# A change to a kernel

A Trainium2 kernel in raw Bass. Each change is traced through the code before it is run; then its result is given, and at the end why.

## The inputs

From the reference program:

~~~python
kernel_name = 'mk_early_fusion_d1_tok_img1024_r4_ef8edb'
~~~

The reference program's inputs, by name, type and shape:

~~~text
x: float32 [8, 3, 96, 96]
txt: float32 [8, 128, 256]
L0_tok_W: float32 [256, 768]
L0_tok_b: float32 [256]
L0_tok_pos_embd: float32 [1, 36, 256]
L0_attn_Wq: float32 [256, 256]
L0_attn_bq: float32 [256]
L0_attn_Wk: float32 [256, 256]
L0_attn_bk: float32 [256]
L0_attn_Wv: float32 [256, 256]
L0_attn_bv: float32 [256]
L0_attn_Wo: float32 [256, 256]
L0_attn_bo: float32 [256]
L0_attn_Wqs: float32 [3, 16]
L0_attn_bqs: float32 [3]
L0_attn_Wks: float32 [3, 16]
L0_attn_bks: float32 [3]
L0_attn_Wvs: float32 [3, 16]
L0_attn_bvs: float32 [3]
L0_attn_temp: float32 []
L0_ffn_Wg: float32 [256, 8]
L0_ffn_bg: float32 [8]
L0_ffn_W1: float32 [8, 256, 1024]
L0_ffn_b1: float32 [8, 1024]
L0_ffn_W2: float32 [8, 1024, 256]
L0_ffn_b2: float32 [8, 256]
~~~

## The kernel

This version passes the check below. Parts that the changes do not touch are left out, as marked.

~~~python
from contextlib import ExitStack
import numpy as np
import concourse.bass as bass
from concourse import mybir
F32 = mybir.dt.float32
F32R = mybir.dt.float32r
I32 = mybir.dt.int32
ACT = mybir.ActivationFunctionType
ALU = mybir.AluOpType
AX = mybir.AxisListType
B, NIMG, NTXT, D, H, HD = 8, 36, 128, 256, 16, 16
PATCH, CH, IMG = 16, 3, 96
PD = CH * PATCH * PATCH
T = NIMG + NTXT
C = T // 2
NBLK = 2 * B
NTOK = B * T
E, HID = 8, 1024
P = 128
SLOTS = 128
TILES = (NTOK - E) // SLOTS + E
G = 4
DC = D // P
KC = PD // P
HC = HID // P
EB = 3
EPS = 1e-5
CONST = {}
SMALL = {}
def _columns(table, *items):
    at = 0
    for name, width in items:
        table[name] = (at, at + width)
        at += width
    return at
CONST_W = _columns(CONST, ("ident", P), ("before", P), ("iota", P), ("sel", G * P), ("restart", P),
                   ("tile_start", 32), ("full", P), ("tokid", NBLK), ("backward", E))
SMALL_W = _columns(SMALL, ("bq", 2), ("bk", 2), ("bv", 2), ("bk_rows", G), ("bqs_rows", 1),
                   ("bks_rows", 1), ("bvs_rows", 1), ("temp", 1), ("b1", E * HC), ("wg", DC * E))
def host_constants():
    c = np.zeros((P, CONST_W), np.float32)
    def put(name, value):
        a, b = CONST[name]
        c[:value.shape[0], a:b] = value.reshape(value.shape[0], b - a)
    put("ident", np.eye(P, dtype=np.float32))
    put("before", np.triu(np.ones((P, P), np.float32), 1))
    put("iota", np.tile(np.arange(P, dtype=np.float32), (P, 1)))
# ... lines 48 to 57 left out
    put("tile_start", np.tile(SLOTS * np.arange(32, dtype=np.float32), (P, 1)))
# ... lines 59 to 61 left out
    put("backward", np.tile(E - np.arange(E, dtype=np.float32), (P, 1)))
    return c
def program(nc, patches, tok_wt, tok_b, pos3, txt, const, small, wq, wk, wv, wk_pad, wv_t, wo_t, wo_pad, mq, ma, mb,
            bo, bg, w1, w2, b2, out):
    x2_dram = nc.dram_tensor("normed_rows", [NTOK + 1, D], F32).ap()
    h2_dram = nc.dram_tensor("residual_rows", [NTOK + 1, D], F32).ap()
    out_rows = out.rearrange("b t d -> (b t) d")
    with ExitStack() as ctx:
        def sb(name, shape, dt=F32, scope=ctx):
            return scope.enter_context(nc.sbuf_tensor(name, shape, dt))
        def sem(name):
            return ctx.enter_context(nc.semaphore(name))
        bank = [ctx.enter_context(nc.psum_tensor(f"bank{i}", [P, 512], F32)) for i in range(8)]
# ... lines 75 to 99 left out
        with ExitStack() as at:
            wqh, wql = (sb(n, [P, DC, 512], F32R, at) for n in ("wqh", "wql"))
            wkh, wkl = (sb(n, [P, DC, 512], F32R, at) for n in ("wkh", "wkl"))
            wch, wcl = (sb(n, [P, DC, 2, P], F32R, at) for n in ("wch", "wcl"))
# ... lines 104 to 106 left out
            qbias = sb("qbias", [P, G], F32, at)
            cbias = sb("cbias", [P, 2], F32, at)
            obias = sb("obias", [C, D], F32, at)
            xhat = sb("xhat", [P, 2, D], F32, at)
            xth, xtl = (sb(n, [P, DC, T], F32R, at) for n in ("xth", "xtl"))
            crossa = sb("crossa", [P, T], F32, at)
            prod = sb("prod", [P, T], F32, at)
            prodh, prodl = (sb(n, [P, T], F32R, at) for n in ("prodh", "prodl"))
            qh, ql = (sb(n, [P, 2, G, T], F32R, at) for n in ("qh", "ql"))
            kh, kl = (sb(n, [P, G, T], F32R, at) for n in ("kh", "kl"))
            kbh, kbl = (sb(n, [P, 2, G, 4, T], F32R, at) for n in ("kbh", "kbl"))
            V = sb("V", [P, 2, 2, H, 32], F32, at)
            mx = sb("mx", [C, 8, 2, 2], F32, at)
            pr = sb("pr", [P, 4, 2, 2, T], F32, at)
            prt = sb("prt", [P, 4, 2, T], F32, at)
            den = sb("den", [P, T], F32, at)
            rden = sb("rden", [P, T], F32, at)
            AO = sb("AO", [P, G, T], F32, at)
# ... lines 125 to 138 left out
        earlier = sb("earlier", [C, E, NBLK])
# ... lines 140 to 162 left out
        Y = sb("Y", [P, D])
        def con(name, rows=P):
            a, b = CONST[name]
            return cst[0:rows, a:b]
        def smal(name):
            a, b = SMALL[name]
            return sml[:, a:b]
        ident = con("ident")
# ... lines 171 to 177 left out
        parts_hi, parts_done = sem("parts_hi"), sem("parts_done")
        xhat_ok = sem("xhat_ok")
        xt_ps, xth_ok, xtl_ok = sem("xt_ps"), sem("xth_ok"), sem("xtl_ok")
        cr_ps, cra_ok, prod_ok, prodh_ok, prods_ok = (sem(n) for n in ("cr_ps", "cra_ok", "prod_ok", "prodh_ok", "prods_ok"))
        q_ps, qh_ok, ql_ok = sem("q_ps"), sem("qh_ok"), sem("ql_ok")
        k_ps, kh_ok, kl_ok = sem("k_ps"), sem("kh_ok"), sem("kl_ok")
        v_ps, v_ok = sem("v_ps"), sem("v_ok")
        kb_ok = [sem("kb_ok0"), sem("kb_ok1")]
        s_ps, mx_ok, sub_ok, exp_ok = sem("s_ps"), sem("mx_ok"), sem("sub_ok"), sem("exp_ok")
        t_ps, prt_ok, pv_ps = sem("t_ps"), sem("prt_ok"), sem("pv_ps")
        den_ok, rden_ok, ao_ok = sem("den_ok"), sem("rden_ok"), sem("ao_ok")
# ... lines 189 to 197 left out
        NW = 11
        PARTS = [(0, 80), (80, C)]
        def first(b):
            return isinstance(b, int) and b == 0
        def few(b):
            return isinstance(b, int) and b < 2
        def kb_count(b, u):
            return 64 * (b - u) + 128
        block = ctx.enter_context(nc.Block())
        @block.sync
        def _(sp):
# ... lines 209 to 234 left out
            def k_blocks(pb, u):
                sp.wait_ge(kh_ok, 2 * pb + 2)
                for j in range(4):
                    sp.dma_start(kbh[32 * j:32 * j + 32, u, :, j, :].bitcast(F32),
                                 kh[32 * j:32 * j + 32, :, :].bitcast(F32)).then_inc(kb_ok[u], 16)
                sp.wait_ge(kl_ok, 2 * pb + 2)
                for j in range(4):
                    sp.dma_start(kbl[32 * j:32 * j + 32, u, :, j, :].bitcast(F32),
                                 kl[32 * j:32 * j + 32, :, :].bitcast(F32)).then_inc(kb_ok[u], 16)
            sp.wait_ge(pads_zero, 1)
            k_blocks(0, 0)
# ... lines 246 to 268 left out
        def _(pe):
# ... lines 270 to 296 left out
            last.then_inc(fold_ps, 1)
            def passes(out_ap, w_hi, w_lo, x_hi, x_lo, more=False):
                terms = [(w, x, d) for w, x in ((w_hi, x_hi), (w_lo, x_hi), (w_hi, x_lo)) for d in range(DC)]
                for n, (w, x, d) in enumerate(terms):
                    last = mm(out_ap, w(d), x(d), start=(n == 0), stop=(not more and n == len(terms) - 1))
                return last
            def turn_x(pb):
                pe.wait_ge(xhat_ok, pb + 1)
                if not first(pb):
                    pe.wait_ge(kl_ok, 2 * pb)
                for c in range(2):
                    for d in range(DC):
                        last = nc.tensor.transpose(bank[6][:, P * (2 * d + c):P * (2 * d + c) + P],
                                                   xhat[:, c, P * d:P * d + P], ident)
                last.then_inc(xt_ps, 1)
            def cross_operands(pb):
                pe.wait_ge(xtl_ok, pb + 1)
                if not first(pb):
                    pe.wait_ge(v_ok, pb)
                for x in range(2):
                    last = passes(bank[7][:, T * x:T * x + T], lambda d: wch[:, d, x, :], lambda d: wcl[:, d, x, :],
                                  lambda d: xth[:, d, :], lambda d: xtl[:, d, :])
                last.then_inc(cr_ps, 1)
            def out_projection(ob):
                pe.wait_ge(ao_ok, G * ob + G)
                for c in range(2):
                    for g in range(G):
                        last = mm(bank[6][0:C, D * c:D * c + D], AO[:, g, C * c:C * c + C], wo_s[:, g, :],
                                  start=(g == 0), stop=(g == G - 1))
                last.then_inc(o_ps, 1)
            def q_groups(pb, half):
                if half == 0:
                    pe.wait_ge(prod_ok, pb + 1)
                elif not few(pb):
                    pe.wait_ge(h_ok, pb - 1)
                for x in range(2):
                    g = 2 * half + x
                    last = passes(bank[7 - half][:, T * x:T * x + T], lambda d: wqh[:, d, P * g:P * g + P],
                                  lambda d: wql[:, d, P * g:P * g + P], lambda d: xth[:, d, :], lambda d: xtl[:, d, :])
                last.then_inc(q_ps, 1)
            def k_groups(pb, half):
                pe.wait_ge(ql_ok, 2 * pb + half + 1)
                if half == 0:
                    pe.wait_ge(prods_ok, pb + 1)
                for x in range(2):
                    g = 2 * half + x
                    o = bank[7 - half][:, T * x:T * x + T]
                    passes(o, lambda d: wkh[:, d, P * g:P * g + P], lambda d: wkl[:, d, P * g:P * g + P],
                           lambda d: xth[:, d, :], lambda d: xtl[:, d, :], more=True)
                    mm(o, sel_r[:, g, :], prodh[:, :], start=False, stop=False)
                    last = mm(o, sel_r[:, g, :], prodl[:, :], start=False, stop=True)
                last.then_inc(k_ps, 1)
            def v_rows(pb):
                pe.wait_ge(kl_ok, 2 * pb + 1)
                for c in range(2):
                    last = passes(bank[7][0:C, D * c:D * c + D], lambda d: xth[:, d, C * c:C * c + C],
                                  lambda d: xtl[:, d, C * c:C * c + C], lambda d: wvh[:, d, :], lambda d: wvl[:, d, :])
                last.then_inc(v_ps, 1)
            def piece(k, pb):
                if k == 0:
                    turn_x(pb)
                elif k == 1:
                    cross_operands(pb)
                elif k == 2:
                    if not few(pb):
                        out_projection(pb - 2)
                elif k in (3, 4):
                    q_groups(pb, k - 3)
                elif k in (5, 6):
                    k_groups(pb, k - 5)
                else:
                    v_rows(pb)
            def scores(b, u, p):
                if p == 0:
                    pe.wait_ge(kb_ok[u], kb_count(b, u))
                g, j = p // 2, 2 * (p % 2)
                for c in range(2):
                    if not (isinstance(b, int) and b == 0 and p == 0):
                        pe.wait_ge(sub_ok, 16 * b + 2 * p + c - 1)
                    for n, (q, kb) in enumerate(((qh, kbh), (ql, kbh), (qh, kbl))):
                        last = mm(bank[c][0:C, 0:2 * T], q[:, u, g, C * c:C * c + C], kb[:, u, g, j:j + 2, :],
                                  start=(n == 0), stop=(n == 2))
                    last.then_inc(s_ps, 1)
            def turn_probs(b, h):
                p = h // 2
                if h % 2 == 0:
                    pe.wait_ge(exp_ok, 8 * b + p + 1)
                if not (isinstance(b, int) and b == 0 and h < 2):
                    pe.wait_ge(prt_ok, 16 * b + h - 1)
                for k in range(2):
                    for c in range(2):
                        at_ = P * (2 * k + c)
                        last = nc.tensor.transpose(bank[2 + h % 2][0:C, at_:at_ + P],
                                                   pr[:, p % 4, c, h % 2, C * k:C * k + C], ident)
                last.then_inc(t_ps, 1)
            def weigh_values(b, u, h):
                g, j = h // 4, h % 4
                if h == 0:
                    pe.wait_ge(v_ok, b + 1)
                if j == 0 and not (isinstance(b, int) and b == 0 and g == 0):
                    pe.wait_ge(ao_ok, G * b + g)
                pe.wait_ge(prt_ok, 16 * b + h + 1)
                for k in range(2):
                    last = mm(bank[4][32 * j:32 * j + 32, 0:T], V[:, u, k, h, :], prt[:, h % 4, k, :],
                              start=(k == 0), stop=(k == 1))
                last.then_inc(pv_ps, 1)
            def batch(b, u, project=True):
                for s in range(11):
                    if s < 8:
                        scores(b, u, s)
                        if project:
                            piece(s, b + 1)
                        elif s == 2:
                            pe.wait_ge(kl_ok, 2 * B)
                            out_projection(b - 1)
                    if 2 <= s < 10:
                        turn_probs(b, 2 * (s - 2))
                        turn_probs(b, 2 * (s - 2) + 1)
                    if s >= 3:
                        weigh_values(b, u, 2 * (s - 3))
                        weigh_values(b, u, 2 * (s - 3) + 1)
            pe.wait_ge(parts_done, 1)
            pe.wait_ge(pads_zero, 1)
            for k in range(8):
# ... lines 421 to 426 left out
            pe.wait_ge(h_ok, B - 1)
            out_projection(B - 1)
            def turn_rows(q):
                pe.wait_ge(x2_ok, 2 * q + 2)
                if q >= 2:
                    pe.wait_ge(g_ok, q - 1)
                for x in range(2):
                    for d in range(DC):
                        n = 2 * x + d
                        last = nc.tensor.transpose(bank[q % 2][:, C * n:C * n + C], X2[:, 2 * q + x, P * d:P * d + P],
                                                   ident[0:C, 0:C])
                last.then_inc(g_ps, 1)
            def gate(q):
                pe.wait_ge(g_ok, q + 1)
                for x in range(2):
                    blk = 2 * q + x
                    for d in range(DC):
                        last = mm(bank[2][0:C, E * blk:E * blk + E], x2t[:, q % 2, 2 * x + d, :],
                                  smal("wg")[:, E * d:E * d + E], start=(d == 0), stop=(d == DC - 1))
                last.then_inc(lg_ps, 1)
# ... lines 447 to 453 left out
            mm(bank[3][0:C, 0:E * NBLK], con("full", C)[:, 0:C], earlier[:, :, :], start=False, stop=True)
            mm(bank[4][:, 0:E], con("full", C), upto[:, :, NBLK - 1], start=True, stop=True).then_inc(rank_ps, 1)
            pe.wait_ge(slots_hot, 1)
            for blk in range(NBLK):
# ... lines 458 to 460 left out
            def turn_tile(t):
                pe.wait_ge(gx_in, 16 * t + 16)
                for d in range(DC):
                    last = nc.tensor.transpose(bank[6][:, P * d:P * d + P], gx[:, P * d:P * d + P], ident)
                last.then_inc(tx_ps, 1)
            def first_product(t, e):
                pe.wait_ge(tx_ok, t + 1)
                for n in range(2):
                    for d in range(DC):
                        last = mm(bank[n][:, :], xt[:, d, :], W1s[:, bass.ds(e, 1), d, 512 * n:512 * n + 512],
                                  start=(d == 0), stop=(d == DC - 1))
                    last.then_inc(l1_ps, 1)
            def turn_hidden(t):
                pe.wait_ge(z_ok, 2 * t + 2)
                for k in range(HC):
                    last = nc.tensor.transpose(bank[2 + k // 4][:, P * (k % 4):P * (k % 4) + P], z[:, P * k:P * k + P], ident)
                    if k % 4 == 3:
                        last.then_inc(zt_ps, 1)
            def second_product(t, e):
                pe.wait_ge(silu_ok, HC * t + HC)
                if not first(t):
                    pe.wait_ge(y1_ok, t)
                for k in range(HC):
                    last = mm(bank[4][:, 0:D], ht[:, k, :], W2s[:, bass.ds(e, 1), k, :], start=(k == 0), stop=(k == HC - 1))
                last.then_inc(l2_ps, 1)
            def expert(t):
                return pe.value_load(et[0:1, bass.ds(t, 1)], min_val=0, max_val=E - 1)
# ... lines 488 to 504 left out
        def _(act):
            fn = nc.scalar.activation
            act.wait_ge(aggr_done, 1)
            fn(sd[:, :], mv[:, :, 1], ACT.Sqrt).then_inc(sd_done, 1)
            def high_x(pb):
                act.wait_ge(xt_ps, pb + 1)
                fn(xth[:, :, :].rearrange("p d (c t) -> p (d c) t", c=2),
                   bank[6][:, :].rearrange("p (n t) -> p n t", t=P)[:, :, 0:C], ACT.Copy).then_inc(xth_ok, 1)
            def cross_a(pb):
                act.wait_ge(cr_ps, pb + 1)
                fn(crossa[:, :], bank[7][:, 0:T], ACT.Identity, bias=cbias[:, 0:1]).then_inc(cra_ok, 1)
            def high_q(pb, u, half):
                act.wait_ge(q_ps, 2 * pb + half + 1)
                for x in range(2):
                    g = 2 * half + x
                    last = fn(qh[:, u, g, :], bank[7 - half][:, T * x:T * x + T], ACT.Identity, bias=qbias[:, g:g + 1])
                last.then_inc(qh_ok, 1)
            def high_k(pb, u, half):
                if half == 0 and not first(pb):
                    act.wait_ge(kb_ok[1 - u], kb_count(pb - 1, 1 - u))
                act.wait_ge(k_ps, 2 * pb + half + 1)
                for x in range(2):
                    g = 2 * half + x
                    last = fn(kh[:, g, :], bank[7 - half][:, T * x:T * x + T], ACT.Identity,
                              bias=smal("bk_rows")[:, g:g + 1])
                last.then_inc(kh_ok, 1)
            def values(pb, u):
                act.wait_ge(v_ps, pb + 1)
                fn(V[0:C, u, :, :, 0:HD], bank[7][0:C, :].rearrange("p (k h f) -> p k h f", k=2, h=H),
                   ACT.Copy).then_inc(v_ok, 1)
            def piece(k, pb, u):
                if k == 0:
                    high_x(pb)
                elif k == 1:
                    cross_a(pb)
                elif k in (3, 4):
                    high_q(pb, u, k - 3)
                elif k in (5, 6):
                    high_k(pb, u, k - 5)
                elif k == 7:
                    values(pb, u)
            def copy_turned(b, h):
                act.wait_ge(t_ps, 16 * b + h + 1)
                if not (isinstance(b, int) and b == 0 and h < 4):
                    act.wait_ge(pv_ps, 16 * b + h - 3)
                fn(prt[0:C, h % 4, :, :].rearrange("p k (c t) -> p (k c) t", c=2),
                   bank[2 + h % 2][0:C, :].rearrange("p (n t) -> p n t", t=P)[:, :, 0:C], ACT.Copy).then_inc(prt_ok, 1)
            def exps(b, p):
                act.wait_ge(sub_ok, 16 * b + 2 * p + 2)
                w = pr[0:C, p % 4, :, :, :]
                fn(w, w, ACT.Exp).then_inc(exp_ok, 1)
            def batch(b, u, project=True):
                for s in range(11):
                    if s < 8 and project:
                        piece(s, b + 1, 1 - u)
                    if 2 <= s < 10:
                        copy_turned(b, 2 * (s - 2))
                        copy_turned(b, 2 * (s - 2) + 1)
                    if s < 8:
                        exps(b, s)
            act.wait_ge(parts_done, 1)
            act.wait_ge(pads_zero, 1)
            for k in range(8):
                piece(k, 0, 0)
# ... lines 569 to 573 left out
            act.wait_ge(aggr_done, 2)
            fn(sd[:, :], mv[:, :, 1], ACT.Sqrt).then_inc(sd_done, 1)
            for q in range(NBLK // 2):
                act.wait_ge(g_ps, q + 1)
                if q >= 2:
                    act.wait_ge(lg_ps, q - 1)
                fn(x2t[:, q % 2, :, :], bank[q % 2][:, 0:4 * C].rearrange("p (n t) -> p n t", t=C),
                   ACT.Copy).then_inc(g_ok, 1)
            act.wait_ge(lgsub_ok, 1)
            fn(ex[:, :, :], ex[:, :, :], ACT.Exp).then_inc(ex_ok, 1)
            def copy_tile(t):
                act.wait_ge(tx_ps, t + 1)
                if not first(t):
                    act.wait_ge(l1_ps, 2 * t)
                fn(xt[:, :, :], bank[6][:, 0:D].rearrange("p (d t) -> p d t", t=P), ACT.Copy).then_inc(tx_ok, 1)
            def silu(t):
                act.wait_ge(b1_ok, t + 1)
                for k in range(HC):
                    if k % 4 == 0:
                        act.wait_ge(zt_ps, 2 * t + k // 4 + 1)
                    fn(ht[:, k, :], bank[2 + k // 4][:, P * (k % 4):P * (k % 4) + P], ACT.Silu,
                       bias=b1c[:, k:k + 1]).then_inc(silu_ok, 1)
            copy_tile(0)
            copy_tile(1)
# ... lines 598 to 603 left out
        def _(dve):
# ... lines 605 to 623 left out
            for d in range(DC):
                v.tensor_scalar(wqh[:, d, :], bank[3 + d][:, :], temp, None, ALU.mult).then_inc(parts_hi, 1)
            v.tensor_copy(wch[:, :, :, :], bank[5][:, :].rearrange("p (d x n) -> p d x n", d=DC, x=2)).then_inc(parts_hi, 1)
            v.tensor_scalar(qbias[:, :], bank[6][:, 0:G], smal("bqs_rows"), temp, ALU.add, ALU.mult)
            v.tensor_tensor(cbias[:, 0:1], bank[6][:, 4:5], smal("bks_rows"), ALU.add)
# ... lines 629 to 635 left out
            v.tensor_tensor(wcl[:, :, :, :], bank[5][:, :].rearrange("p (d x n) -> p d x n", d=DC, x=2),
                            wch[:, :, :, :].bitcast(F32), ALU.subtract).then_inc(parts_done, 1)
            def row_stats(round_):
                for blk in range(NBLK):
# ... lines 640 to 653 left out
            def normed(pb):
                if not first(pb):
                    dve.wait_ge(xt_ps, pb)
                for c in range(2):
                    blk = 2 * pb + c
                    last = v.tensor_scalar(xhat[0:C, c:c + 1, :], Hs[:, bass.ds(blk, 1), :], mv[:, bass.ds(blk, 1), 0],
                                           rstd[:, bass.ds(blk, 1)], ALU.subtract, ALU.mult)
                last.then_inc(xhat_ok, 1)
            def low_x(pb):
                dve.wait_ge(xth_ok, pb + 1)
                v.tensor_tensor(xtl[:, :, :].rearrange("p d (c t) -> p (d c) t", c=2),
                                bank[6][:, :].rearrange("p (n t) -> p n t", t=P)[:, :, 0:C],
                                xth[:, :, :].bitcast(F32).rearrange("p d (c t) -> p (d c) t", c=2),
                                ALU.subtract).then_inc(xtl_ok, 1)
            def cross_products(pb):
                dve.wait_ge(cra_ok, pb + 1)
                v.scalar_tensor_tensor(prod[:, :], bank[7][:, T:2 * T], cbias[:, 1:2], crossa[:, :],
                                       ALU.add, ALU.mult).then_inc(prod_ok, 1)
            def low_q(pb, u, half):
                dve.wait_ge(qh_ok, 2 * pb + half + 1)
                for x in range(2):
                    g = 2 * half + x
                    last = v.scalar_tensor_tensor(ql[:, u, g, :], bank[7 - half][:, T * x:T * x + T], qbias[:, g:g + 1],
                                                  qh[:, u, g, :].bitcast(F32), ALU.add, ALU.subtract)
                last.then_inc(ql_ok, 1)
            def low_k(pb, u, half):
                if half == 0 and not first(pb):
                    dve.wait_ge(kb_ok[1 - u], kb_count(pb - 1, 1 - u))
                dve.wait_ge(kh_ok, 2 * pb + half + 1)
                for x in range(2):
                    g = 2 * half + x
                    last = v.scalar_tensor_tensor(kl[:, g, :], bank[7 - half][:, T * x:T * x + T],
                                                  smal("bk_rows")[:, g:g + 1], kh[:, g, :].bitcast(F32),
                                                  ALU.add, ALU.subtract)
                last.then_inc(kl_ok, 1)
            def add_out(ob):
                dve.wait_ge(hb_ok, ob + 1)
                dve.wait_ge(o_ps, ob + 1)
                rows = Hs[:, bass.ds(2 * ob, 2), :]
                v.tensor_tensor(rows, bank[6][0:C, :].rearrange("p (c d) -> p c d", c=2), rows, ALU.add).then_inc(h_ok, 1)
            def piece(k, pb, u):
                if k == 0:
                    low_x(pb)
                elif k == 1:
                    cross_products(pb)
                elif k == 2:
                    if not few(pb):
                        add_out(pb - 2)
                elif k in (3, 4):
                    low_q(pb, u, k - 3)
                elif k in (5, 6):
                    low_k(pb, u, k - 5)
            def shift(b, p):
                for c in range(2):
                    n = 2 * p + c
                    sc = bank[c][0:C, 0:2 * T].rearrange("p (h t) -> p h t", h=2)
                    dve.wait_ge(s_ps, 16 * b + n + 1)
                    v.tensor_reduce(mx[:, p, c, :], sc, AX.X, ALU.max).then_inc(mx_ok, 1)
                    if c == 0 and not (isinstance(b, int) and b == 0 and p < 4):
                        dve.wait_ge(t_ps, 16 * b + 2 * p - 6)
                    dve.wait_ge(mx_ok, 16 * b + n + 1)
                    v.tensor_tensor(pr[0:C, p % 4, c, :, :], sc, mx[:, p, c, :].unsqueeze(2).to_broadcast([C, 2, T]),
                                    ALU.subtract).then_inc(sub_ok, 1)
            def normalise(b, g):
                dve.wait_ge(parts_done, 1)
                dve.wait_ge(pv_ps, 16 * b + 4 * g + 4)
                v.stream_shuffle(den[:, :], bank[4][:, 0:T], [16 + (i % 16) for i in range(32)]).then_inc(den_ok, 1)
                dve.wait_ge(den_ok, G * b + g + 1)
                v.reciprocal(rden[:, :], den[:, :]).then_inc(rden_ok, 1)
                if g == 0 and not first(b):
                    dve.wait_ge(o_ps, b)
                dve.wait_ge(rden_ok, G * b + g + 1)
                v.tensor_tensor(AO[:, g, :], bank[4][:, 0:T], rden[:, :], ALU.mult).then_inc(ao_ok, 1)
            def batch(b, u, project=True, norm_next=True):
                for s in range(11):
                    if s < 8 and project:
                        piece(s, b + 1, 1 - u)
                    if s == 2 and not project:
                        add_out(b - 1)
                    if s < 8:
                        shift(b, s)
                    if s == 6 and project and norm_next:
                        normed(b + 2)
                    if s >= 4 and s % 2 == 0:
                        normalise(b, (s - 4) // 2)
# ... lines 739 to 751 left out
            add_out(B - 1)
            count = [0]
            def link(ins):
                count[0] += 1
                ins.then_inc(dve_step, 1)
                dve.wait_ge(dve_step, count[0])
            dve.wait_ge(h_ok, B)
            row_stats(2)
            for blk in range(NBLK):
                v.tensor_scalar(X2[:, blk, :], Hs[:, blk, :], mv[:, blk, 0:1], rstd[:, blk:blk + 1],
                                ALU.subtract, ALU.mult).then_inc(x2_ok, 1)
            dve.wait_ge(ld_b2, 32)
            dve.wait_ge(lg_ps, NBLK // 2)
# ... lines 765 to 767 left out
            wide = lgmax[:, :].unsqueeze(2).to_broadcast([C, NBLK, E])
            v.tensor_tensor(ex[:, :, :], lg[:, :, :], wide, ALU.subtract).then_inc(lgsub_ok, 1)
            link(v.tensor_tensor(hit[:, :, :], lg[:, :, :], wide, ALU.is_equal))
            link(v.tensor_tensor(hit[:, :, :], hit[:, :, :], con("backward", C).unsqueeze(1).to_broadcast([C, NBLK, E]), ALU.mult))
# ... lines 772 to 774 left out
            link(v.tensor_tensor_scan(upto[:, :, :].rearrange("p e b -> p (e b)"), con("restart", C),
                                      onehot[:, :, :].rearrange("p e b -> p (e b)"), 0.0, ALU.mult, ALU.add))
            v.tensor_tensor(earlier[:, :, :], upto[:, :, :], onehot[:, :, :], ALU.subtract).then_inc(hot_ok, 1)
            dve.wait_ge(ex_ok, 1)
            link(v.tensor_reduce(exsum[:, :], ex[:, :, :], AX.X, ALU.add))
# ... lines 780 to 802 left out
            v.tensor_tensor(tile_hot[:, :, 0, :], tile_hot[:, :, 0, :],
                            con("tokid", C).unsqueeze(2).to_broadcast([C, NBLK, TILES]), ALU.mult).then_inc(slots_hot, 1)
            link(v.tensor_tensor(et_cmp[:, :, :], tiles_upto[0:1, :].unsqueeze(1).to_broadcast([1, TILES, E]),
                                 con("iota", 1)[:, 0:TILES].unsqueeze(2).to_broadcast([1, TILES, E]), ALU.is_le))
# ... lines 807 to 811 left out
            def expert(t):
                return dve.value_load(et[0:1, bass.ds(t, 1)], min_val=0, max_val=E - 1)
            def tile_bias(t, e):
                if not first(t):
                    dve.wait_ge(silu_ok, HC * t)
                v.tensor_copy(b1c[:, :].unsqueeze(1), smal("b1").rearrange("p (e k) -> p e k", e=E)[:, bass.ds(e, 1), :]).then_inc(b1_ok, 1)
            def copy_hidden(t):
                if not first(t):
                    dve.wait_ge(zt_ps, 2 * t)
                for n in range(2):
                    dve.wait_ge(l1_ps, 2 * t + n + 1)
                    v.tensor_copy(z[:, 512 * n:512 * n + 512], bank[n][:, :]).then_inc(z_ok, 1)
            def finish(t, e):
                dve.wait_ge(l2_ps, t + 1)
                if not first(t):
                    dve.wait_ge(y_ok, t)
                v.tensor_tensor(y1[:, :].unsqueeze(1), bank[4][:, 0:D].unsqueeze(1), b2_s[:, bass.ds(e, 1), :], ALU.add).then_inc(y1_ok, 1)
                dve.wait_ge(gh_in, 16 * t + 16)
                if not first(t):
                    dve.wait_ge(sc_out, 16 * t)
                dve.wait_ge(y1_ok, t + 1)
                v.scalar_tensor_tensor(Y[:, :], y1[:, :], wslot[:, bass.ds(t, 1)], gh[:, :], ALU.mult, ALU.add).then_inc(y_ok, 1)
# ... lines 834 to 853 left out
            def parts_of_products(pb):
                pool.wait_ge(prod_ok, pb + 1)
                g.tensor_tensor(prodh[:, :], prod[:, :], con("full")[:, 0:1].to_broadcast([P, T]), ALU.mult).then_inc(prodh_ok, 1)
                pool.wait_ge(prodh_ok, pb + 1)
                g.tensor_tensor(prodl[:, :], prod[:, :], prodh[:, :].bitcast(F32), ALU.subtract).then_inc(prods_ok, 1)
            def add_out_bias(b):
                rows = Hs[:, bass.ds(2 * b, 2), :]
                g.tensor_tensor(rows, rows, obias[:, :].unsqueeze(1).to_broadcast([C, 2, D]), ALU.add).then_inc(hb_ok, 1)
# ... lines 862 to 871 left out
            def gather_normed(t):
                g.indirect_dma_start(out=gx[:, :], out_offset=None, in_=x2_dram,
                                     in_offset=bass.IndirectOffsetOnAxis(ap=ids[:, t:t + 1], axis=0)).then_inc(gx_in, 16)
            def gather_residual(t):
                g.indirect_dma_start(out=gh[:, :], out_offset=None, in_=h2_dram,
                                     in_offset=bass.IndirectOffsetOnAxis(ap=ids[:, t:t + 1], axis=0)).then_inc(gh_in, 16)
            def scatter(t):
                pool.wait_ge(y_ok, t + 1)
                g.indirect_dma_start(out=out_rows, out_offset=bass.IndirectOffsetOnAxis(ap=ids[:, t:t + 1], axis=0),
                                     in_=Y[:, :], in_offset=None, bounds_check=NTOK - 1, oob_is_err=False).then_inc(sc_out, 16)
# ... lines 882 to 893 left out
def kernel(x, txt, L0_tok_W, L0_tok_b, L0_tok_pos_embd, L0_attn_Wq, L0_attn_bq, L0_attn_Wk, L0_attn_bk, L0_attn_Wv,
# ... lines 895 to 948 left out
    args = {k: nc.dram_tensor(f"in_{k}", a.shape, mybir.dt.from_np(a.dtype), kind="ExternalInput").ap()
            for k, a in arrays.items()}
    out = nc.dram_tensor("out_0", (B, T, D), F32, kind="ExternalOutput").ap()
# ... lines 952 to 955 left out
~~~

## The check

Each version is built for the chip and then run in the instruction-level simulator with its race detector on. The run must end, and the outputs must be finite and agree with the reference within bounds. A version can fail by a data race, a semaphore race, a deadlock, NaN or inf, wrong values, a read of memory that it has not written, or a refusal by the build. The simulator fills memory that was never written with NaN and refuses most reads of bytes that still belong to an earlier tile.

## Change 1, to the kernel above

~~~diff
--- before.py
+++ after.py
@@ -71,7 +71,10 @@
             return scope.enter_context(nc.sbuf_tensor(name, shape, dt))
         def sem(name):
             return ctx.enter_context(nc.semaphore(name))
-        bank = [ctx.enter_context(nc.psum_tensor(f"bank{i}", [P, 512], F32)) for i in range(8)]
+        pair01 = ctx.enter_context(nc.psum_tensor("bank01", [P, 2, 512], F32))
+        pair23 = ctx.enter_context(nc.psum_tensor("bank23", [P, 2, 512], F32))
+        bank = [pair01[:, 0, :], pair01[:, 1, :], pair23[:, 0, :], pair23[:, 1, :]]
+        bank += [ctx.enter_context(nc.psum_tensor(f"bank{i}", [P, 512], F32)) for i in range(4, 8)]
         Hs = sb("Hs", [C, NBLK, D])
         cst = sb("cst", [P, CONST_W])
         sml = sb("sml", [P, SMALL_W])
@@ -201,6 +204,10 @@
             return isinstance(b, int) and b == 0
         def few(b):
             return isinstance(b, int) and b < 2
+        def piece_bank(pb, piece_):
+            alone = {"x": 0, "cross": 1, "q0": 2, "q1": 3, "k0": 4, "k1": 5, "v": 7}
+            shared = {"x": 6, "cross": 7, "q0": 7, "q1": 6, "k0": 7, "k1": 6, "v": 7}
+            return bank[(alone if first(pb) else shared)[piece_]]
         def kb_count(b, u):
             return 64 * (b - u) + 128
         block = ctx.enter_context(nc.Block())
@@ -302,11 +309,11 @@
                 return last
             def turn_x(pb):
                 pe.wait_ge(xhat_ok, pb + 1)
-                if not first(pb):
+                if not few(pb):
                     pe.wait_ge(kl_ok, 2 * pb)
                 for c in range(2):
                     for d in range(DC):
-                        last = nc.tensor.transpose(bank[6][:, P * (2 * d + c):P * (2 * d + c) + P],
+                        last = nc.tensor.transpose(piece_bank(pb, "x")[:, P * (2 * d + c):P * (2 * d + c) + P],
                                                    xhat[:, c, P * d:P * d + P], ident)
                 last.then_inc(xt_ps, 1)
             def cross_operands(pb):
@@ -314,7 +321,7 @@
                 if not first(pb):
                     pe.wait_ge(v_ok, pb)
                 for x in range(2):
-                    last = passes(bank[7][:, T * x:T * x + T], lambda d: wch[:, d, x, :], lambda d: wcl[:, d, x, :],
+                    last = passes(piece_bank(pb, "cross")[:, T * x:T * x + T], lambda d: wch[:, d, x, :], lambda d: wcl[:, d, x, :],
                                   lambda d: xth[:, d, :], lambda d: xtl[:, d, :])
                 last.then_inc(cr_ps, 1)
             def out_projection(ob):
@@ -325,31 +332,33 @@
                                   start=(g == 0), stop=(g == G - 1))
                 last.then_inc(o_ps, 1)
             def q_groups(pb, half):
-                if half == 0:
+                if half == 0 and not first(pb):
                     pe.wait_ge(prod_ok, pb + 1)
-                elif not few(pb):
+                elif half == 1 and not few(pb):
                     pe.wait_ge(h_ok, pb - 1)
                 for x in range(2):
                     g = 2 * half + x
-                    last = passes(bank[7 - half][:, T * x:T * x + T], lambda d: wqh[:, d, P * g:P * g + P],
+                    last = passes(piece_bank(pb, f"q{half}")[:, T * x:T * x + T], lambda d: wqh[:, d, P * g:P * g + P],
                                   lambda d: wql[:, d, P * g:P * g + P], lambda d: xth[:, d, :], lambda d: xtl[:, d, :])
                 last.then_inc(q_ps, 1)
             def k_groups(pb, half):
-                pe.wait_ge(ql_ok, 2 * pb + half + 1)
+                if not first(pb):
+                    pe.wait_ge(ql_ok, 2 * pb + half + 1)
                 if half == 0:
                     pe.wait_ge(prods_ok, pb + 1)
                 for x in range(2):
                     g = 2 * half + x
-                    o = bank[7 - half][:, T * x:T * x + T]
+                    o = piece_bank(pb, f"k{half}")[:, T * x:T * x + T]
                     passes(o, lambda d: wkh[:, d, P * g:P * g + P], lambda d: wkl[:, d, P * g:P * g + P],
                            lambda d: xth[:, d, :], lambda d: xtl[:, d, :], more=True)
                     mm(o, sel_r[:, g, :], prodh[:, :], start=False, stop=False)
                     last = mm(o, sel_r[:, g, :], prodl[:, :], start=False, stop=True)
                 last.then_inc(k_ps, 1)
             def v_rows(pb):
-                pe.wait_ge(kl_ok, 2 * pb + 1)
+                if not first(pb):
+                    pe.wait_ge(kl_ok, 2 * pb + 1)
                 for c in range(2):
-                    last = passes(bank[7][0:C, D * c:D * c + D], lambda d: xth[:, d, C * c:C * c + C],
+                    last = passes(piece_bank(pb, "v")[0:C, D * c:D * c + D], lambda d: xth[:, d, C * c:C * c + C],
                                   lambda d: xtl[:, d, C * c:C * c + C], lambda d: wvh[:, d, :], lambda d: wvl[:, d, :])
                 last.then_inc(v_ps, 1)
             def piece(k, pb):
@@ -358,10 +367,12 @@
                 elif k == 1:
                     cross_operands(pb)
                 elif k == 2:
+                    q_groups(pb, 0)
+                elif k == 3:
                     if not few(pb):
                         out_projection(pb - 2)
-                elif k in (3, 4):
-                    q_groups(pb, k - 3)
+                elif k == 4:
+                    q_groups(pb, 1)
                 elif k in (5, 6):
                     k_groups(pb, k - 5)
                 else:
@@ -369,52 +380,51 @@
             def scores(b, u, p):
                 if p == 0:
                     pe.wait_ge(kb_ok[u], kb_count(b, u))
+                if not (isinstance(b, int) and b == 0 and p == 0):
+                    pe.wait_ge(sub_ok, 8 * b + p)
                 g, j = p // 2, 2 * (p % 2)
                 for c in range(2):
-                    if not (isinstance(b, int) and b == 0 and p == 0):
-                        pe.wait_ge(sub_ok, 16 * b + 2 * p + c - 1)
                     for n, (q, kb) in enumerate(((qh, kbh), (ql, kbh), (qh, kbl))):
                         last = mm(bank[c][0:C, 0:2 * T], q[:, u, g, C * c:C * c + C], kb[:, u, g, j:j + 2, :],
                                   start=(n == 0), stop=(n == 2))
-                    last.then_inc(s_ps, 1)
-            def turn_probs(b, h):
-                p = h // 2
-                if h % 2 == 0:
-                    pe.wait_ge(exp_ok, 8 * b + p + 1)
-                if not (isinstance(b, int) and b == 0 and h < 2):
-                    pe.wait_ge(prt_ok, 16 * b + h - 1)
-                for k in range(2):
-                    for c in range(2):
-                        at_ = P * (2 * k + c)
-                        last = nc.tensor.transpose(bank[2 + h % 2][0:C, at_:at_ + P],
-                                                   pr[:, p % 4, c, h % 2, C * k:C * k + C], ident)
+                last.then_inc(s_ps, 1)
+            def turn_probs(b, p):
+                pe.wait_ge(exp_ok, 8 * b + p + 1)
+                if not (isinstance(b, int) and b == 0 and p == 0):
+                    pe.wait_ge(prt_ok, 8 * b + p)
+                for x in range(2):
+                    for k in range(2):
+                        for c in range(2):
+                            at_ = P * (2 * k + c)
+                            last = nc.tensor.transpose(bank[2 + x][0:C, at_:at_ + P],
+                                                       pr[:, p % 4, c, x, C * k:C * k + C], ident)
                 last.then_inc(t_ps, 1)
-            def weigh_values(b, u, h):
-                g, j = h // 4, h % 4
-                if h == 0:
+            def weigh_values(b, u, p):
+                g = p // 2
+                if p == 0:
                     pe.wait_ge(v_ok, b + 1)
-                if j == 0 and not (isinstance(b, int) and b == 0 and g == 0):
+                if p % 2 == 0 and not (isinstance(b, int) and b == 0 and g == 0):
                     pe.wait_ge(ao_ok, G * b + g)
-                pe.wait_ge(prt_ok, 16 * b + h + 1)
-                for k in range(2):
-                    last = mm(bank[4][32 * j:32 * j + 32, 0:T], V[:, u, k, h, :], prt[:, h % 4, k, :],
-                              start=(k == 0), stop=(k == 1))
+                pe.wait_ge(prt_ok, 8 * b + p + 1)
+                for h in (2 * p, 2 * p + 1):
+                    j = h % 4
+                    for k in range(2):
+                        last = mm(bank[4][32 * j:32 * j + 32, 0:T], V[:, u, k, h, :], prt[:, h % 4, k, :],
+                                  start=(k == 0), stop=(k == 1))
                 last.then_inc(pv_ps, 1)
             def batch(b, u, project=True):
-                for s in range(11):
-                    if s < 8:
-                        scores(b, u, s)
-                        if project:
-                            piece(s, b + 1)
-                        elif s == 2:
-                            pe.wait_ge(kl_ok, 2 * B)
-                            out_projection(b - 1)
-                    if 2 <= s < 10:
-                        turn_probs(b, 2 * (s - 2))
-                        turn_probs(b, 2 * (s - 2) + 1)
-                    if s >= 3:
-                        weigh_values(b, u, 2 * (s - 3))
-                        weigh_values(b, u, 2 * (s - 3) + 1)
+                for s in range(8):
+                    scores(b, u, s)
+                    tb, tu, tp = (b, u, s - 2) if s >= 2 else (b - 1, 1 - u, s + 6)
+                    if s >= 2 or not first(b):
+                        turn_probs(tb, tp)
+                    if project:
+                        piece(s, b + 1)
+                    elif s == 3:
+                        pe.wait_ge(kl_ok, 2 * B)
+                        out_projection(b - 1)
+                    if s >= 2 or not first(b):
+                        weigh_values(tb, tu, tp)
             pe.wait_ge(parts_done, 1)
             pe.wait_ge(pads_zero, 1)
             for k in range(8):
@@ -424,6 +434,9 @@
                 batch(2 * i + 1, 1)
                 batch(2 * i + 2, 0)
             batch(B - 1, 1, project=False)
+            for p in (6, 7):
+                turn_probs(B - 1, p)
+                weigh_values(B - 1, 1, p)
             pe.wait_ge(h_ok, B - 1)
             out_projection(B - 1)
             def turn_rows(q):
@@ -509,15 +522,15 @@
             def high_x(pb):
                 act.wait_ge(xt_ps, pb + 1)
                 fn(xth[:, :, :].rearrange("p d (c t) -> p (d c) t", c=2),
-                   bank[6][:, :].rearrange("p (n t) -> p n t", t=P)[:, :, 0:C], ACT.Copy).then_inc(xth_ok, 1)
+                   piece_bank(pb, "x")[:, :].rearrange("p (n t) -> p n t", t=P)[:, :, 0:C], ACT.Copy).then_inc(xth_ok, 1)
             def cross_a(pb):
                 act.wait_ge(cr_ps, pb + 1)
-                fn(crossa[:, :], bank[7][:, 0:T], ACT.Identity, bias=cbias[:, 0:1]).then_inc(cra_ok, 1)
+                fn(crossa[:, :], piece_bank(pb, "cross")[:, 0:T], ACT.Identity, bias=cbias[:, 0:1]).then_inc(cra_ok, 1)
             def high_q(pb, u, half):
                 act.wait_ge(q_ps, 2 * pb + half + 1)
                 for x in range(2):
                     g = 2 * half + x
-                    last = fn(qh[:, u, g, :], bank[7 - half][:, T * x:T * x + T], ACT.Identity, bias=qbias[:, g:g + 1])
+                    last = fn(qh[:, u, g, :], piece_bank(pb, f"q{half}")[:, T * x:T * x + T], ACT.Identity, bias=qbias[:, g:g + 1])
                 last.then_inc(qh_ok, 1)
             def high_k(pb, u, half):
                 if half == 0 and not first(pb):
@@ -525,43 +538,44 @@
                 act.wait_ge(k_ps, 2 * pb + half + 1)
                 for x in range(2):
                     g = 2 * half + x
-                    last = fn(kh[:, g, :], bank[7 - half][:, T * x:T * x + T], ACT.Identity,
+                    last = fn(kh[:, g, :], piece_bank(pb, f"k{half}")[:, T * x:T * x + T], ACT.Identity,
                               bias=smal("bk_rows")[:, g:g + 1])
                 last.then_inc(kh_ok, 1)
             def values(pb, u):
                 act.wait_ge(v_ps, pb + 1)
-                fn(V[0:C, u, :, :, 0:HD], bank[7][0:C, :].rearrange("p (k h f) -> p k h f", k=2, h=H),
+                fn(V[0:C, u, :, :, 0:HD], piece_bank(pb, "v")[0:C, :].rearrange("p (k h f) -> p k h f", k=2, h=H),
                    ACT.Copy).then_inc(v_ok, 1)
             def piece(k, pb, u):
                 if k == 0:
                     high_x(pb)
                 elif k == 1:
                     cross_a(pb)
-                elif k in (3, 4):
-                    high_q(pb, u, k - 3)
+                elif k in (2, 4):
+                    high_q(pb, u, k // 2 - 1)
                 elif k in (5, 6):
                     high_k(pb, u, k - 5)
                 elif k == 7:
                     values(pb, u)
-            def copy_turned(b, h):
-                act.wait_ge(t_ps, 16 * b + h + 1)
-                if not (isinstance(b, int) and b == 0 and h < 4):
-                    act.wait_ge(pv_ps, 16 * b + h - 3)
-                fn(prt[0:C, h % 4, :, :].rearrange("p k (c t) -> p (k c) t", c=2),
-                   bank[2 + h % 2][0:C, :].rearrange("p (n t) -> p n t", t=P)[:, :, 0:C], ACT.Copy).then_inc(prt_ok, 1)
+            def copy_turned(b, p):
+                act.wait_ge(t_ps, 8 * b + p + 1)
+                if not (isinstance(b, int) and b == 0 and p < 2):
+                    act.wait_ge(pv_ps, 8 * b + p - 1)
+                r = 2 * (p % 2)
+                fn(prt[0:C, r:r + 2, :, :].rearrange("p h k (c t) -> p h (k c) t", c=2),
+                   pair23[0:C, :, :].rearrange("p h (n t) -> p h n t", t=P)[:, :, :, 0:C], ACT.Copy).then_inc(prt_ok, 1)
             def exps(b, p):
-                act.wait_ge(sub_ok, 16 * b + 2 * p + 2)
+                act.wait_ge(sub_ok, 8 * b + p + 1)
                 w = pr[0:C, p % 4, :, :, :]
                 fn(w, w, ACT.Exp).then_inc(exp_ok, 1)
             def batch(b, u, project=True):
-                for s in range(11):
-                    if s < 8 and project:
+                for s in range(8):
+                    if s >= 2:
+                        copy_turned(b, s - 2)
+                    elif not first(b):
+                        copy_turned(b - 1, s + 6)
+                    exps(b, s)
+                    if project:
                         piece(s, b + 1, 1 - u)
-                    if 2 <= s < 10:
-                        copy_turned(b, 2 * (s - 2))
-                        copy_turned(b, 2 * (s - 2) + 1)
-                    if s < 8:
-                        exps(b, s)
             act.wait_ge(parts_done, 1)
             act.wait_ge(pads_zero, 1)
             for k in range(8):
@@ -571,6 +585,8 @@
                 batch(2 * i + 1, 1)
                 batch(2 * i + 2, 0)
             batch(B - 1, 1, project=False)
+            for p in (6, 7):
+                copy_turned(B - 1, p)
             act.wait_ge(aggr_done, 2)
             fn(sd[:, :], mv[:, :, 1], ACT.Sqrt).then_inc(sd_done, 1)
             for q in range(NBLK // 2):
@@ -662,18 +678,18 @@
             def low_x(pb):
                 dve.wait_ge(xth_ok, pb + 1)
                 v.tensor_tensor(xtl[:, :, :].rearrange("p d (c t) -> p (d c) t", c=2),
-                                bank[6][:, :].rearrange("p (n t) -> p n t", t=P)[:, :, 0:C],
+                                piece_bank(pb, "x")[:, :].rearrange("p (n t) -> p n t", t=P)[:, :, 0:C],
                                 xth[:, :, :].bitcast(F32).rearrange("p d (c t) -> p (d c) t", c=2),
                                 ALU.subtract).then_inc(xtl_ok, 1)
             def cross_products(pb):
                 dve.wait_ge(cra_ok, pb + 1)
-                v.scalar_tensor_tensor(prod[:, :], bank[7][:, T:2 * T], cbias[:, 1:2], crossa[:, :],
+                v.scalar_tensor_tensor(prod[:, :], piece_bank(pb, "cross")[:, T:2 * T], cbias[:, 1:2], crossa[:, :],
                                        ALU.add, ALU.mult).then_inc(prod_ok, 1)
             def low_q(pb, u, half):
                 dve.wait_ge(qh_ok, 2 * pb + half + 1)
                 for x in range(2):
                     g = 2 * half + x
-                    last = v.scalar_tensor_tensor(ql[:, u, g, :], bank[7 - half][:, T * x:T * x + T], qbias[:, g:g + 1],
+                    last = v.scalar_tensor_tensor(ql[:, u, g, :], piece_bank(pb, f"q{half}")[:, T * x:T * x + T], qbias[:, g:g + 1],
                                                   qh[:, u, g, :].bitcast(F32), ALU.add, ALU.subtract)
                 last.then_inc(ql_ok, 1)
             def low_k(pb, u, half):
@@ -682,7 +698,7 @@
                 dve.wait_ge(kh_ok, 2 * pb + half + 1)
                 for x in range(2):
                     g = 2 * half + x
-                    last = v.scalar_tensor_tensor(kl[:, g, :], bank[7 - half][:, T * x:T * x + T],
+                    last = v.scalar_tensor_tensor(kl[:, g, :], piece_bank(pb, f"k{half}")[:, T * x:T * x + T],
                                                   smal("bk_rows")[:, g:g + 1], kh[:, g, :].bitcast(F32),
                                                   ALU.add, ALU.subtract)
                 last.then_inc(kl_ok, 1)
@@ -696,28 +712,26 @@
                     low_x(pb)
                 elif k == 1:
                     cross_products(pb)
-                elif k == 2:
+                elif k == 3:
                     if not few(pb):
                         add_out(pb - 2)
-                elif k in (3, 4):
-                    low_q(pb, u, k - 3)
+                elif k in (2, 4):
+                    low_q(pb, u, k // 2 - 1)
                 elif k in (5, 6):
                     low_k(pb, u, k - 5)
+            def find_max(b, p):
+                dve.wait_ge(s_ps, 8 * b + p + 1)
+                v.tensor_reduce(mx[:, p, :, :], scored, AX.X, ALU.max).then_inc(mx_ok, 1)
             def shift(b, p):
-                for c in range(2):
-                    n = 2 * p + c
-                    sc = bank[c][0:C, 0:2 * T].rearrange("p (h t) -> p h t", h=2)
-                    dve.wait_ge(s_ps, 16 * b + n + 1)
-                    v.tensor_reduce(mx[:, p, c, :], sc, AX.X, ALU.max).then_inc(mx_ok, 1)
-                    if c == 0 and not (isinstance(b, int) and b == 0 and p < 4):
-                        dve.wait_ge(t_ps, 16 * b + 2 * p - 6)
-                    dve.wait_ge(mx_ok, 16 * b + n + 1)
-                    v.tensor_tensor(pr[0:C, p % 4, c, :, :], sc, mx[:, p, c, :].unsqueeze(2).to_broadcast([C, 2, T]),
-                                    ALU.subtract).then_inc(sub_ok, 1)
+                if not (isinstance(b, int) and b == 0 and p < 4):
+                    dve.wait_ge(t_ps, 8 * b + p - 3)
+                dve.wait_ge(mx_ok, 8 * b + p + 1)
+                v.tensor_tensor(pr[0:C, p % 4, :, :, :], scored, mx[:, p, :, :].unsqueeze(3).to_broadcast([C, 2, 2, T]),
+                                ALU.subtract).then_inc(sub_ok, 1)
+            scored = pair01[0:C, :, 0:2 * T].rearrange("p c (h t) -> p c h t", h=2)
+            def take_sums():
+                v.stream_shuffle(den[:, :], bank[4][:, 0:T], [16 + (i % 16) for i in range(32)]).then_inc(den_ok, 1)
             def normalise(b, g):
-                dve.wait_ge(parts_done, 1)
-                dve.wait_ge(pv_ps, 16 * b + 4 * g + 4)
-                v.stream_shuffle(den[:, :], bank[4][:, 0:T], [16 + (i % 16) for i in range(32)]).then_inc(den_ok, 1)
                 dve.wait_ge(den_ok, G * b + g + 1)
                 v.reciprocal(rden[:, :], den[:, :]).then_inc(rden_ok, 1)
                 if g == 0 and not first(b):
@@ -725,17 +739,20 @@
                 dve.wait_ge(rden_ok, G * b + g + 1)
                 v.tensor_tensor(AO[:, g, :], bank[4][:, 0:T], rden[:, :], ALU.mult).then_inc(ao_ok, 1)
             def batch(b, u, project=True, norm_next=True):
-                for s in range(11):
-                    if s < 8 and project:
-                        piece(s, b + 1, 1 - u)
-                    if s == 2 and not project:
-                        add_out(b - 1)
-                    if s < 8:
-                        shift(b, s)
+                for s in range(8):
+                    find_max(b, s)
+                    complete = s in (4, 6) or (s in (0, 2) and not first(b))
+                    if complete:
+                        take_sums()
+                    shift(b, s)
+                    if complete:
+                        normalise(*((b, s // 2 - 2) if s >= 4 else (b - 1, s // 2 + 2)))
                     if s == 6 and project and norm_next:
                         normed(b + 2)
-                    if s >= 4 and s % 2 == 0:
-                        normalise(b, (s - 4) // 2)
+                    if project:
+                        piece(s, b + 1, 1 - u)
+                    elif s == 3:
+                        add_out(b - 1)
             dve.wait_ge(pads_zero, 1)
             normed(0)
             for k in range(8):
@@ -749,6 +766,10 @@
             batch(B - 3, 1)
             batch(B - 2, 0, norm_next=False)
             batch(B - 1, 1, project=False)
+            for g in (2, 3):
+                dve.wait_ge(pv_ps, 8 * (B - 1) + 2 * g + 2)
+                take_sums()
+                normalise(B - 1, g)
             add_out(B - 1)
             count = [0]
             def link(ins):
~~~

### Trace

1. Hunks in order.
- PSUM: banks 0-3 become views of `bank01` and `bank23` ([P,2,512]); banks 4-7 stay.
- `piece_bank`: pb=0 uses 0,1,2,3,4,5,7; later pb uses 6,7.
- `turn_x`: the `kl_ok` wait is dropped for pb=1. `q_groups`, `k_groups`, `v_rows`: waits dropped for pb=0.
- PE `piece`: q0 moves to k=2, out_projection to k=3.
- `scores`, `turn_probs`, `weigh_values`: one increment per pair p (8 per batch). The last two pairs of a batch run in the next batch's steps 0 and 1, with a tail for the last batch.
- ACT: paired `copy_turned`, one `exps` per pair, pieces last in each step.
- DVE: `find_max`, `shift`, `take_sums`; `normalise` loses its `parts_done` and `pv_ps` waits; tail with g=2,3.

2. PSUM space and views. 2×4096 + 4×2048 = 16384 bytes, exactly the 16 KiB per partition. Each half of a pair is 2048 bytes, so each view is one bank. Reslicing a view is what `ident[0:C, 0:C]` already does. Every matmul output, such as `bank[c][0:C, 0:2 * T]` (328 columns), stays within one bank.

3. Are the two-bank reads legal and shaped right? `scored` is [82,2,2,164] with free steps 512,164,1. The reduction over X gives [82,2,2], equal to `mx[:, p, :, :]`. The subtraction broadcasts mx on a fourth axis and writes contiguous `pr[0:C, p % 4]`. `copy_turned` reads [82,2,4,82] with steps 512,128,1; its output merges (k c), since 164 = 2×82. Each has three free dims. The Trainium skill's advanced-details page says one instruction may read several PSUM banks. VectorE gets only one tensor input from PSUM, since mx is in SBUF. `scored` is bound after the function definitions but before any call.

4. pb=0 without waits. x→0, cross→1, q0→2, q1→3, k0→4, k1→5, v→7 are all distinct, so no piece overwrites another. Data waits remain: `xhat_ok`, `xtl_ok`, `prods_ok`. Setup reads of banks 3-6 by DVE precede `parts_done`, which PE awaits. Other setup uses of banks are in left-out lines and not guessed at.
Is `crossa` protected without PE's `prod_ok` wait? `cross_a(1)` needs `cr_ps` 2, issued after k0(0), which waited on `prods_ok` 1, itself after `prod_ok` 1. Closed.

5. Handover from pb=0 to batch 0. `scores(0,0,0)` waits `kb_ok[0]` ≥ 128, the eight DMAs of 16, issued after `kh_ok` and `kl_ok` reach 2. DVE's last `low_k` is in order after its reads of banks 0-5; ACT's reads of those banks precede them. So banks 0-4 are free.

6. pb=1: `turn_x` writes bank 6 with no `kl_ok` wait. pb=0 never used bank 6. Does `xth` get overwritten too early? `high_x(1)` waits `xt_ps` 2, whose transpose follows `v_rows(0)` on PE. The TensorE page states that matmuls complete in program order. `xtl` follows `xth_ok` 2. Closed.

7. Middle pb, say 5, in new order.
- x in bank 6: `kl_ok` 10 closes k1(4).
- cross in 7: `v_ok` 5.
- q0 in 7: `prod_ok` 6.
- out_projection(3) in 6: x's readers are closed by the `xtl_ok` 6 already awaited; AO by `ao_ok` 16.
- q1 in 6: `h_ok` 4, which is `add_out(3)`.
- k0 in 7: `ql_ok` 11. k1 in 6: `ql_ok` 12. v in 7: `kl_ok` 11.
ACT and DVE use `k // 2 - 1`: k=2 gives 0, k=4 gives 1, matching PE.

8. Scores ring. `scores(b,p)` waits `sub_ok` 8b+p, so the preceding pair's subtraction has read both banks. `find_max` waits `s_ps` 8b+p+1 and `shift` waits `mx_ok` 8b+p+1, giving the same-engine read its semaphore. pr slot p%4: b=0,p=4 waits `t_ps` 1, turn_probs(0,0); b=1,p=0 waits 5, pair 4. Both are the slot's former tenant.

9. Transposes and prt. `turn_probs` waits `exp_ok` 8b+p+1 and `prt_ok` 8b+p, so banks 2 and 3 were copied. Slots r = 2(p%2) and x give h%4. `copy_turned` waits `pv_ps` 8b+p-1, the weigh of p-2; for b=0,p=2 that is 1. Correct. Source column n=2k+c agrees with `at_ = P * (2 * k + c)`.

10. `take_sums` reads bank 4 with no `pv_ps` wait. Is the group finished? At b, s=4, DVE has passed `s_ps` 8b+5. On PE, scores(b,4) follows step 3's weigh of pair 1, completing heads 0-3. s=6: step 5's pair 3. s=0: the former batch's step 7, pair 5, group 2. s=2: step 1, pair 7, group 3. The group arguments s//2-2 and s//2+2 agree. The skill's in-order matmul completion makes the `s_ps` increment cover the earlier weighs.
Could PE write bank 4 meanwhile? Step 4 weighs pair 2 and waits `ao_ok` 4b+1; step 6 waits 4b+2; step 0 waits 4(b-1)+3; step 2 waits 4b. Each needs the corresponding AO multiply, DVE's last read of the bank. No collision.
The removed `parts_done` wait is implied, because PE passed it before any score.

11. den, rden, AO. `den_ok` G*b+g+1 orders the shuffle before the reciprocal, `rden_ok` orders the multiply. normalise(b,0) waits `o_ps` b: b=1 needs out_projection(0), PE step 3 of batch 1, before DVE step 4. Groups 2 and 3 of b-1 come at s=0,2, before out_projection(b-1) waits `ao_ok` 4b at step 3.

12. Other double buffers. V[1-u] is still read by the former batch's pairs 6,7 at steps 0,1; `values` waits for `v_ps` from step 7. qh/ql[1-u] are written after `q_ps` of step 2 or 4, behind all scores(b-1). `normed(b+2)` waits `xt_ps` b+2, turn_x(b+1) done.

13. Can it deadlock? PE step s needs sub from DVE step s-1, exp(s-2) from ACT step s-2 and copy(s-3) from ACT step s-1. Its weigh needs copy(s-2) at ACT step s, which needs this step's t_ps (issued earlier) and weigh(s-4). Pieces need DVE pieces of earlier steps: cross at 1 needs low_x at 0, q0 at 2 needs step 1, q1 at 4 needs add_out at 3, k0 at 5 needs step 2. DVE step 3's add_out needs PE step 3's projection, which needs AO from DVE step 2. No cycle.

14. Tail, b=7. DVE g=2 waits `pv_ps` 62, pair 5 from step 7, then `ao_ok` reaches 31. PE weigh(7,…,6) waits exactly 31. g=3 waits 64. ACT copies pairs 6,7. Step 3 without project: `kl_ok` 16, out_projection(6), add_out(6). Afterwards `h_ok` 7 and `ao_ok` 32. Totals agree, and the later phase's banks are drained through `prt_ok` and `x2_ok`.

15. Weighing. No fault was found. The riskiest new access is `take_sums` reading bank 4 without `pv_ps`; `dve.wait_ge(s_ps, 8 * b + p + 1)` with PE order closes it on the data side, and `pe.wait_ge(ao_ok, G * b + g)` on the overwrite side. Remaining doubt lies in left-out setup uses of banks 0-2 and 7. The forecast is a pass.

Verdict before the run: it passes the check (chance of passing: 86 in 100).

### Result

The version passed the check.

## Why change 1 passed

A near version failed with a data race:

~~~text
PsumBankConflict: PSUM bank conflict (core 0): PE WRITE(bank6) and the earlier Activation READ(bank6) both use PSUM bank 6, partitions 0-31, and nothing orders them: the earlier instruction is Activation instruction #12 and engine PE is only synchronized with Activation instructions through #11.
Prior Instruction I-1983 : ACT Activation wait:S[v_ps]>=1 out=[dt.float32@V_set:[[2048, 82], [32, 32], [1, 16]]] in=[dt.float32@bank6_set:[[512, 82], [1, 512]], 0, 1, 0] func=ActivationFunctionType.Copy  update:S[v_ok]++1
[cut]
~~~

From that version to this one:

~~~diff
--- before.py
+++ after.py
@@ -206,5 +206,5 @@
             return isinstance(b, int) and b < 2
         def piece_bank(pb, piece_):
-            alone = {"x": 0, "cross": 1, "q0": 2, "q1": 3, "k0": 4, "k1": 5, "v": 6}
+            alone = {"x": 0, "cross": 1, "q0": 2, "q1": 3, "k0": 4, "k1": 5, "v": 7}
             shared = {"x": 6, "cross": 7, "q0": 7, "q1": 6, "k0": 7, "k1": 6, "v": 7}
             return bank[(alone if first(pb) else shared)[piece_]]
~~~

The easiest place to break is the handover from pb=0 to pb=1. The change drops `pe.wait_ge(kl_ok, 2 * pb)` from `turn_x(1)` through `if not few(pb)`; neither that wait nor any that is left orders PE's write of bank 6 after ACT's copy in `values(0)`. The `kb_ok[0]` wait in `scores(0, 0, 0)`, which precedes it on PE, covers the readers of the k pieces but not that copy. Having no wait on `v_ok` in `turn_x(1)` is sound only if the v piece of pb=0 did not use bank 6. The line that keeps it so is `alone = {..., "k1": 5, "v": 7}`.

In the near version the entry was `"v": 6`. Its message names ACT's copy into `V` (`wait:S[v_ps]>=1`, input `bank6`) against a later PE write to bank6, with PE synchronized with ACT only through #11. The writer's instruction is cut; it is likely the first transpose of `turn_x(1)`, whose remaining wait, `xhat_ok`, comes from DVE and does not cover `values(0)`.

With v in bank 7, the next writer of that bank is `cross_operands(1)`, which keeps `if not first(pb): pe.wait_ge(v_ok, pb)`, that is `v_ok` ≥ 1, the increment of that very copy. The deciding rule, two engines on one bank and quadrant must be ordered, stands in the message and in the Trainium skill's PSUM page.

The trace in hindsight. The forecast was right. Steps 4 and 6 decide it: step 4 lists v→7 and step 6 says "pb=0 never used bank 6", which is exactly what the near version broke. Neither states that bank 7's next writer, `cross_operands(1)`, waits `v_ok` ≥ 1; step 7 gives that wait only for pb 5.

Step 7 gives `ao_ok` 16 for out_projection(3), and the code waits `G * ob + G` = 4·3+4 = 16.

Step 15 ranked `take_sums` as riskiest; the near failure lay in the bank handover instead. Its doubt about left-out setup uses of banks is settled for the checker by the pass; the chip is not run.

To carry over. When a change drops a wait for one iteration because buffers were renamed, list each bank's last reader in the old mapping and first writer in the new one, and find the remaining wait that orders that pair.
